# A change to a kernel

A Trainium2 kernel in raw Bass. Each change is traced through the code before it is run; then its result is given, and at the end why.

## The inputs

From the reference program:

~~~python
kernel_name = 'mk_xattn_ffn_d1_seqx_r8_0f091e'
~~~

The reference program's inputs, by name, type and shape:

~~~text
x: float32 [2, 512, 128]
ctx_1024: float32 [2, 77, 128]
mask_Bx1xSxS2_ik1: int32 [2, 1, 512, 77]
L0_xattn_Wv: float32 [8, 8]
L0_xattn_Wk: float32 [8, 8]
L0_xattn_Wq: float32 [8, 8]
L0_xattn_Wo: float32 [128, 128]
L0_xattn_bo: float32 [128]
L0_ffn_router_w: float32 [8, 128]
L0_ffn_w_fc: float32 [8, 512, 128]
L0_ffn_w_proj: float32 [8, 128, 512]
L0_ffn_shared_fc: float32 [512, 128]
L0_ffn_shared_proj: float32 [128, 512]
~~~

## The kernel

This version passes the check below. Parts that the changes do not touch are left out, as marked.

~~~python
from collections import namedtuple
from contextlib import ExitStack
import concourse.bass as bass
from concourse import mybir
F32 = mybir.dt.float32
F32R = mybir.dt.float32r
BF16 = mybir.dt.bfloat16
I32 = mybir.dt.int32
ALU = mybir.AluOpType
ACT = mybir.ActivationFunctionType
AX_X = mybir.AxisListType.X
P = 128
B, S, D = 2, 512, 128
NT = B * S // P
TB = S // P
H, HD = 16, 8
SK = 77
SKP = 80
UH = H // 2
JH = 4
NU = NT * 2
UPB = TB * 2
CH = UH * SKP // P
NE = 8
NN = NE + 1
FF = 512
FT = FF // P
BPN = B * FT
NB = NN * BPN
LAG = 6
LOOP = (3, 2)
TLAG = 3
PNR = 4
WARM = 9
EPS = 1e-5
MASKED = -1e20
SCALE = 1.0 / float(D) ** 0.5
SMALL = 3 * HD
Net = namedtuple("Net", "n half odd")
def net(n):
    return Net(n, n // 2, n % 2)
def following(m):
    return Net(m.n + 1, m.half + 1 if m.odd else m.half, 1 - m.odd)
def preceding(m):
    return Net(m.n - 1, m.half if m.odd else m.half - 1, 1 - m.odd)
def slot_of(m):
    return 1 - m.odd
def known(m):
    return isinstance(m.n, int)
UNITS = [(0, 0), (1, 0), (0, 1), (1, 1)] + [(n, h) for n in range(2, NN) for h in range(B)]
BLOCKS = [(net(n), h, f) for n, h in UNITS for f in range(FT)]
EARLY = 2 * BPN
def number(block):
    m, h, f = block
    if known(m):
        return UNITS.index((m.n, h)) * FT + f
    return BPN * m.n + FT * h + f
def back(block, d):
    m, h, f = block
    if known(m):
        return BLOCKS[number(block) - d]
    q = FT * h + f - d
    return (m, q // FT, q % FT) if q >= 0 else (preceding(m), (q + BPN) // FT, (q + BPN) % FT)
def place(block):
    m, h, f = block
    return number(block) % BPN if known(m) else FT * h + f
def on_pool(block):
    m, h, f = block
    return f == FT - 1 or (known(m) and m.n < 2 and f == 1)
def low_count(block):
    m, h, f = block
    if known(m):
        return sum(on_pool(b) == on_pool(block) for b in BLOCKS[:number(block) + 1])
    early = EARLY // FT
    if on_pool(block):
        return early + 2 * m.n + h + 1
    return 3 * (2 * m.n + h) + f + 1 - early
def xattn_moe(nc, x, ctx_t, mask, small, wo_r, bo, w_all, out):
    ctx = ExitStack()
    with ctx:
        def sb(name, shape, dt):
            return ctx.enter_context(nc.sbuf_tensor(name, shape, dt))
        def sem(name):
            return ctx.enter_context(nc.semaphore(name))
        root_dram = nc.dram_tensor("root_dram", (NE, B * S), F32).ap()
# ... lines 86 to 102 left out
        xn_hi = sb("xn_hi", [P, B, S], F32R)
        xn_lo = sb("xn_lo", [P, B, S], F32R)
# ... lines 105 to 108 left out
        hid_hi = shared[:, 0:BPN * S].rearrange("p (i s) -> p i s", i=BPN)
        hid_lo = shared[:, BPN * S:2 * BPN * S].rearrange("p (i s) -> p i s", i=BPN)
# ... lines 111 to 127 left out
        x2 = sb("x2", [P, NT, D], F32)
        xn2 = sb("xn2", [P, NT, D], F32)
        xn2_t = sb("xn2_t", [P, B, S], F32)
        x2_hi = sb("x2_hi", [P, B, S], F32R)
        x2_lo = sb("x2_lo", [P, B, S], F32R)
# ... lines 133 to 142 left out
        w_raw = sb("w_raw", [P, 2, 2 * FF], F32)
        w_hi = sb("w_hi", [P, 2, 2 * FF], F32R)
        w_lo = sb("w_lo", [P, 2, 2 * FF], F32R)
        root_b = sb("root_b", [P, 2, B, S], F32)
        xs = sb("xs", [P, B, S], F32)
        xs_hi = sb("xs_hi", [P, B, S], F32R)
        xs_lo = sb("xs_lo", [P, B, S], F32R)
# ... lines 150 to 153 left out
        ps = ctx.enter_context(nc.psum_tensor("ps", [P, 8, 512], F32))
        PROB_BANK = (4, 5)
        Y_BANK = (4, 5)
        PV_BANK, MISC_BANK = 6, 7
        ROOT_BANK = (6, 7)
        SPREAD_BANK = (5, 6)
        X_BANK = (6, 7, 4, 5)
# ... lines 161 to 177 left out
        score_done, max_done, sub_done, exp_done, sum_done, rec_done, norm_done = (sem(n) for n in (
            "score_done", "max_done", "sub_done", "exp_done", "sum_done", "rec_done", "norm_done"))
        pt_done, pt_read, pv_half, attn_read, proj_o = (sem(n) for n in (
            "pt_done", "pt_read", "pv_half", "attn_read", "proj_o"))
        x2_done, xt2_done, xn2_read, x2_hi_done, x2_lo_done = (sem(n) for n in (
            "x2_done", "xt2_done", "xn2_read", "x2_hi_done", "x2_lo_done"))
# ... lines 184 to 187 left out
        w_hi_done = [sem("w_hi_done_up"), sem("w_hi_done_down")]
        w_lo_done = [sem("w_lo_done_up"), sem("w_lo_done_down")]
        xs_first_done = sem("xs_first_done")
        xs_done, xs_hi_done, xs_lo_done = sem("xs_done"), sem("xs_hi_done"), sem("xs_lo_done")
        hid_lo_pool_done = sem("hid_lo_pool_done")
        up_done, relu_done, square_done, hid_hi_done, hid_lo_done, down_done = (sem(n) for n in (
            "up_done", "relu_done", "square_done", "hid_hi_done", "hid_lo_done", "down_done"))
        y_read, y_t_done, y_ready = sem("y_read"), sem("y_t_done"), sem("y_ready")
        def at_least(eng, s, n):
            if not isinstance(n, int) or n > 0:
                eng.wait_ge(s, n)
        def heads_of(bank):
            return ps[:, bank, 0:JH * SK].rearrange("p (j k) -> p j k", k=SK)
        def wait_low(eng, b):
            eng.wait_ge(hid_lo_pool_done if on_pool(b) else hid_lo_done, low_count(b))
        def part_of(part):
            return slice(part * FF, (part + 1) * FF)
        UP, DOWN = 0, 1
        def run_networks(eng, network):
            first, pairs = LOOP
            for n in range(2, first):
                network(net(n))
            with eng.Fori(0, pairs) as k:
                network(Net(2 * k + first, k + first // 2, 1))
                network(Net(2 * k + first + 1, k + first // 2 + 1, 0))
            for n in range(first + 2 * pairs, NN):
                network(net(n))
        block = ctx.enter_context(nc.Block())
        @block.sync
        def _(sp):
# ... lines 218 to 226 left out
            sp.dma_start(bo_sb[:, :], bo.partition_broadcast(P)).then_inc(bo_in, 16)
            def load_w(m, part):
                slot = slot_of(m)
                at_least(sp, w_lo_done[part], m.n - 1)
                sp.dma_start(w_raw[:, slot, part_of(part)], w_all[m.n, :, part_of(part)])\
                  .then_inc(w_in[slot][part], 16)
            def load_root(m, h):
                slot = slot_of(m)
                at_least(sp, xs_done, 2 * (m.n - 4) + h + 1)
                sp.dma_start(root_b[:, slot, h, :],
                             root_dram[m.n - 1, h * S:(h + 1) * S].partition_broadcast(P))\
                  .then_inc(root_in[slot][h], 16)
# ... lines 239 to 260 left out
        def _(pool):
            steps = [0]
            def link(ins):
                steps[0] += 1
                ins.then_inc(pool_step, 1)
                pool.wait_ge(pool_step, steps[0])
# ... lines 267 to 276 left out
            def root_inverse(i, which, g):
                pool.wait_ge(var_ready, i + 1)
                pool.tensor_tensor(rstd[:, which, g * TB:(g + 1) * TB], var_eps[:, which, g * TB:(g + 1) * TB],
                                   minus_half[:, :], ALU.pow).then_inc(rstd_ready, 1)
            def mask_to_bias(b):
                pool.wait_ge(mask_in[b], 16)
                pool.tensor_scalar(mask_bias[:, b * TB:(b + 1) * TB, :], mask_sb[:, b * TB:(b + 1) * TB, :],
                                   0.0, MASKED, ALU.is_equal, ALU.mult).then_inc(bias_ready, 1)
# ... lines 285 to 294 left out
            def normalise(k):
                pool.wait_ge(rec_done, k + 1)
                at_least(pool, pt_done, 2 * (k - PNR + 1))
                pool.tensor_tensor(prob_n[:, k % PNR, :, 0:SK], prob[:, k % 2, :, :],
                                   s_rec[:, k % 2, :].unsqueeze(2).broadcast_to([P, UH, SK]),
                                   ALU.mult).then_inc(norm_done, 1)
            def v_blocks(b):
                pool.wait_ge(kv_read, 2)
                pool.tensor_tensor(vblk_t[:, b, :, 0:SK], v_t[:, b, :].unsqueeze(1).broadcast_to([P, H, SK]),
                                   head_mask[:, :].unsqueeze(2).broadcast_to([P, H, SK]),
                                   ALU.mult).then_inc(vblk_t_ready, 1)
            def split_lo(m, part):
                slot, at = slot_of(m), part_of(part)
                pool.wait_ge(w_hi_done[part], m.n + 1)
                pool.tensor_tensor(w_lo[:, slot, at], w_raw[:, slot, at], w_hi[:, slot, at].bitcast(F32),
                                   ALU.subtract).then_inc(w_lo_done[part], 1)
            def key_blocks_low(half):
                pool.wait_ge(kq_split, 2)
                heads = slice(half * UH, half * UH + UH)
                pool.tensor_tensor(kblk_lo[:, 1, heads, :],
                                   kq_lo[:, 1, :].bitcast(F32).unsqueeze(1).broadcast_to([P, UH, SK]),
                                   head_mask[:, heads].unsqueeze(2).broadcast_to([P, UH, SK]), ALU.mult)\
                    .then_inc(kblk_lo1_ready, 1)
# ... lines 318 to 336 left out
            def roots(b):
                pool.wait_ge(top2_done, b + 1)
                link(pool.tensor_tensor(r_w[:, b, :, :], r_w[:, b, :, :], half[:, :, :], ALU.pow))
                link(pool.tensor_tensor(r_term[:, :, :, :], r_sel[:, b, :, :, :],
                                        r_w[:, b, :, :].unsqueeze(3).broadcast_to([P, 2, TB, NE]), ALU.mult))
                pool.tensor_tensor(root[:, b, :, :], r_term[:, 0, :, :], r_term[:, 1, :, :], ALU.add)\
                    .then_inc(root_done, 1)
                pool.wait_ge(root_done, b + 1)
            def scale_x(m, h):
                pool.wait_ge(root_in[slot_of(m)][h], 16 * m.half)
                pool.wait_ge(xs_lo_done, 2 * (m.n - 2) + h + 1)
                pool.tensor_tensor(xs[:, h, :], xn2_t[:, h, :], root_b[:, slot_of(m), h, :], ALU.mult)\
                    .then_inc(xs_done, 1)
            def hid_low(b):
                pool.wait_ge(hid_hi_done, number(b) + 1)
                pool.tensor_tensor(hid_lo[:, place(b), :], hid[:, b[2], :], hid_hi[:, place(b), :].bitcast(F32),
                                   ALU.subtract).then_inc(hid_lo_pool_done, 1)
            roots(0)
            root_inverse(3, 1, 1)
            for i in range(1, EARLY - 1, 2):
                hid_low(BLOCKS[i])
                if i == 7:
                    roots(1)
                if i == 11:
                    scale_x(net(2), 0)
                if i == 13:
                    split_lo(net(2), UP)
                    scale_x(net(2), 1)
            def network(m):
                last = known(m) and m.n == NN - 1
                if not last:
                    scale_x(following(m), 0)
                if not (known(m) and m.n == 2):
                    split_lo(m, DOWN)
                hid_low(back((m, 0, 0), 1))
                if known(m) and m.n == 2:
                    split_lo(m, DOWN)
                if not last:
                    split_lo(following(m), UP)
                    scale_x(following(m), 1)
                hid_low((m, 0, FT - 1))
# ... lines 378 to 380 left out
        def _(act):
# ... lines 382 to 384 left out
            act.wait_ge(kv_done, 1)
            act.activation(k_t[:, :], ps[:, PROB_BANK[0], 0:B * SK], ACT.Copy).then_inc(kv_read, 1)
            act.activation(v_t[:, :, :].rearrange("p b k -> p (b k)"),
                           ps[:, PROB_BANK[0], 256:256 + B * SK], ACT.Copy).then_inc(kv_read, 1)
            for t in range(TB):
                act.wait_ge(xt_done, t + 1)
                act.activation(xn_hi[:, 0, t * P:(t + 1) * P], ps[:, X_BANK[t], 0:P], ACT.Copy)\
                    .then_inc(xn_hi_done, 1)
            def exps(k):
                act.wait_ge(sub_done, k + 1)
                at_least(act, norm_done, k - 1)
                act.activation(prob[:, k % 2, :, :], s_sub[:, k % 2, :, :], ACT.Exp, scale=SCALE)\
                    .then_inc(exp_done, 1)
            def read_transposed(k):
                b, half, qt = k // UPB, k % UPB // TB, k % TB
                if b > 0:
                    act.wait_ge(pv_half, half + 1)
                at = 0
                for i, cnt in enumerate((3, CH - 3)):
                    act.wait_ge(pt_done, 2 * k + i + 1)
                    act.activation(prob_t[:, half, at:at + cnt, qt * P:(qt + 1) * P],
                                   ps[:, PROB_BANK[i], 0:cnt * P].rearrange("p (c q) -> p c q", q=P),
                                   ACT.Copy).then_inc(pt_read, 1)
                    at += cnt
            def read_attn(b):
                act.wait_ge(pv_half, 2 * b + 2)
                if b > 0:
                    act.wait_ge(proj_o, b)
                act.activation(attn_t[:, :], ps[:, PV_BANK, :], ACT.Copy).then_inc(attn_read, 1)
            def read_xn2(b):
                act.wait_ge(xt2_done, TB * (b + 1))
                act.activation(xn2_t[:, b, :], ps[:, MISC_BANK, :], ACT.Copy).then_inc(xn2_read, 1)
            def split_hi(m, part):
                slot, at = slot_of(m), part_of(part)
                act.wait_ge(w_in[slot][part], 16 * (m.half + 1))
                if not known(m) or m.n >= 2:
                    done = (up_done, down_done)[part]
                    act.wait_ge(done, number((net(0), 1, FT - 1)) + 1 if known(m) and m.n == 2 else BPN * (m.n - 1))
                act.activation(w_hi[:, slot, at], w_raw[:, slot, at], ACT.Copy).then_inc(w_hi_done[part], 1)
            def router_exp(b):
                act.wait_ge(logit_read, b + 1)
                act.activation(r_exp[:, b, :, :], r_exp[:, b, :, :], ACT.Exp).then_inc(rexp_done, 1)
            for k in range(NU + TLAG):
# ... lines 428 to 431 left out
                if k == 6:
                    act.wait_ge(xt_done, NT)
                    act.activation(xn_hi[:, 1, :], ps[:, PV_BANK, :], ACT.Copy).then_inc(xn_hi_done, 1)
                if 3 <= k < 8:
                    r = k - 3
# ... lines 437 to 441 left out
                    read_transposed(k - TLAG)
                if k in (8, 9, 10, 11):
                    split_hi(net((k - 8) // 2), k % 2)
                if k == 18:
                    read_xn2(0)
            def relu(b):
                i, f = number(b), b[2]
                act.wait_ge(up_done, i + 1)
                at_least(act, square_done, i - 1)
                act.activation(hid_r[:, f % 2, :], ps[:, f, :], ACT.Relu).then_inc(relu_done, 1)
            def square(b):
                i, f = number(b), b[2]
                act.wait_ge(relu_done, i + 1)
                if not isinstance(i, int) or i >= FT:
                    wait_low(act, back(b, FT))
                act.activation(hid[:, f, :], hid_r[:, f % 2, :], ACT.Square).then_inc(square_done, 1)
            def read_root(b):
                act.wait_ge(root_t_done, b + 1)
                act.activation(root_t[:, b, :], ps[0:TB * NE, ROOT_BANK[b], 0:P], ACT.Copy).then_inc(root_t_read, 1)
            router_exp(0)
            read_attn(1)
            for i in range(EARLY):
                relu(BLOCKS[i])
                if i > 0 and i != FT:
                    square(BLOCKS[i - 1])
                if i == FT - 1:
                    square(BLOCKS[i])
                    read_root(0)
                    read_xn2(1)
                    router_exp(1)
                if i == 11:
                    read_root(1)
                if i == 13:
                    split_hi(net(2), UP)
            def network(m):
                for h in range(B):
                    for f in range(FT):
                        relu((m, h, f))
                        square(back((m, h, f), 1))
                        if known(m) and m.n == 2 and (h, f) == (0, 3):
                            split_hi(m, DOWN)
                        if not (known(m) and m.n == NN - 1):
                            if (h, f) == (0, 1):
                                split_hi(following(m), UP)
                            if (h, f) == (B - 1, FT - 1):
                                split_hi(following(m), DOWN)
            run_networks(act, network)
            square(BLOCKS[NB - 1])
            for h in range(B):
                act.wait_ge(down_done, NB if h else NB - FT)
                act.activation(y_t[:, h, :], ps[:, Y_BANK[h], :], ACT.Copy).then_inc(y_read, 1)
        @block.vector
        def _(dve):
            steps = [0]
            def step(ins):
                steps[0] += 1
                ins.then_inc(dve_step, 1)
            def link(ins):
                step(ins)
                dve.wait_ge(dve_step, steps[0])
            def layer_norm_stats(which, src, g):
                for t in range(g * TB, (g + 1) * TB):
                    last = dve.bn_stats(stats[:, which, t, :], src[:, t, :])
                link(last)
                for t in range(g * TB, (g + 1) * TB):
                    last = dve.bn_aggr(mv[:, which, t, :], stats[:, which, t, :])
                link(last)
                dve.tensor_scalar(var_eps[:, which, g * TB:(g + 1) * TB], mv[:, which, g * TB:(g + 1) * TB, 1],
                                  EPS, None, ALU.add).then_inc(var_ready, 1)
            def layer_norm_apply(i, which, src, dst, g):
                dve.wait_ge(rstd_ready, i + 1)
                for t in range(g * TB, (g + 1) * TB):
                    dve.tensor_scalar(dst[:, t, :], src[:, t, :], mv[:, which, t, 0:1],
                                      rstd[:, which, t:t + 1], ALU.subtract, ALU.mult).then_inc(xn_ready, 1)
# ... lines 516 to 531 left out
            def key_blocks(dst, src, b, half, ready):
                heads = slice(half * UH, half * UH + UH)
                dve.tensor_tensor(dst[:, b, heads, :],
                                  src[:, b, :].bitcast(F32).unsqueeze(1).broadcast_to([P, UH, SK]),
                                  head_mask[:, heads].unsqueeze(2).broadcast_to([P, UH, SK]), ALU.mult)\
                    .then_inc(ready, 1)
# ... lines 538 to 544 left out
            def scores_max(k):
                dve.wait_ge(score_done, k + 1)
                dve.tensor_reduce(s_max[:, k % 2, :].rearrange("p (g j) -> p g j", j=JH),
                                  ps[:, 2 * (k % 2):2 * (k % 2) + 2, 0:JH * SK]
                                  .rearrange("p g (j k) -> p g j k", k=SK), AX_X, ALU.max)\
                    .then_inc(max_done, 1)
            def scores_sub(k):
                dve.wait_ge(max_done, k + 1)
                at_least(dve, exp_done, k - 1)
                dve.tensor_tensor(s_sub[:, k % 2, :, :].rearrange("p (g j) k -> p g j k", j=JH),
                                  ps[:, 2 * (k % 2):2 * (k % 2) + 2, 0:JH * SK]
                                  .rearrange("p g (j k) -> p g j k", k=SK),
                                  s_max[:, k % 2, :].rearrange("p (g j) -> p g j", j=JH).unsqueeze(3)
                                  .broadcast_to([P, 2, JH, SK]), ALU.subtract).then_inc(sub_done, 1)
            def probs_sum(k):
                dve.wait_ge(exp_done, k + 1)
                dve.tensor_reduce(s_sum[:, k % 2, :], prob[:, k % 2, :, :], AX_X, ALU.add).then_inc(sum_done, 1)
            def probs_rec(k):
                dve.wait_ge(sum_done, k + 1)
                at_least(dve, norm_done, k - 1)
                dve.reciprocal(s_rec[:, k % 2, :], s_sum[:, k % 2, :]).then_inc(rec_done, 1)
            def residual(b):
                dve.wait_ge(proj_o, b + 1)
                dve.wait_ge(xbo_ready, 1)
                dve.tensor_tensor(x2[:, b * TB:(b + 1) * TB, :],
                                  ps[:, MISC_BANK, :].rearrange("p (t d) -> p t d", d=D),
                                  x_bo[:, b * TB:(b + 1) * TB, :], ALU.add).then_inc(x2_done, 1)
                dve.wait_ge(x2_done, b + 1)
            def split_x2(b):
                dve.wait_ge(xn2_read, b + 1)
                dve.tensor_copy(x2_hi[:, b, :], xn2_t[:, b, :]).then_inc(x2_hi_done, 1)
                dve.wait_ge(x2_hi_done, b + 1)
                dve.tensor_tensor(x2_lo[:, b, :], xn2_t[:, b, :], x2_hi[:, b, :].bitcast(F32), ALU.subtract)\
                    .then_inc(x2_lo_done, 1)
            for k in range(NU + 1):
                if k < NU:
                    scores_max(k)
# ... lines 582 to 598 left out
                if k == 7:
                    dve.wait_ge(xn_hi_done, TB + 1)
                    dve.tensor_tensor(xn_lo[:, 1, :], ps[:, PV_BANK, :], xn_hi[:, 1, :].bitcast(F32),
                                      ALU.subtract).then_inc(xn_lo_done, 1)
                if k == 16:
                    residual(0)
                    layer_norm_stats(1, x2, 0)
                    layer_norm_apply(2, 1, x2, xn2, 0)
            split_x2(0)
            def router_sub(b):
                dve.wait_ge(logit_done, b + 1)
                logits = ps[:, (MISC_BANK, PV_BANK)[b], 0:TB * NE].rearrange("p (t e) -> p t e", e=NE)
                link(dve.tensor_reduce(r_s[:, 0, :], logits, AX_X, ALU.max))
                dve.tensor_tensor(r_exp[:, b, :, :], logits,
                                  r_s[:, 0, :].unsqueeze(2).broadcast_to([P, TB, NE]), ALU.subtract)\
                    .then_inc(logit_read, 1)
            def over_experts(a):
                return a.unsqueeze(2).broadcast_to([P, TB, NE])
            order = prio[:, :].unsqueeze(1).broadcast_to([P, TB, NE])
            def router_first(b):
                dve.wait_ge(rexp_done, b + 1)
                link(dve.tensor_reduce(r_s[:, 0, :], r_exp[:, b, :, :], AX_X, ALU.add))
                link(dve.reciprocal(r_s[:, 1, :], r_s[:, 0, :]))
                link(dve.tensor_tensor(r_p[:, :, :], r_exp[:, b, :, :], over_experts(r_s[:, 1, :]), ALU.mult))
                link(dve.tensor_reduce(r_s[:, 2, :], r_p[:, :, :], AX_X, ALU.max))
                link(dve.tensor_tensor(r_a[:, :, :], r_p[:, :, :], over_experts(r_s[:, 2, :]), ALU.is_equal))
                link(dve.tensor_tensor(r_a[:, :, :], r_a[:, :, :], order, ALU.mult))
                link(dve.tensor_reduce(r_s[:, 4, :], r_a[:, :, :], AX_X, ALU.max))
            def router_second(b):
                link(dve.tensor_tensor(r_sel[:, b, 0, :, :], r_a[:, :, :], over_experts(r_s[:, 4, :]), ALU.is_equal))
                link(dve.scalar_tensor_tensor(r_a[:, :, :], r_sel[:, b, 0, :, :], -2.0, r_p[:, :, :],
                                              ALU.mult, ALU.add))
                link(dve.tensor_reduce(r_s[:, 3, :], r_a[:, :, :], AX_X, ALU.max))
            def router_weight(b):
                step(dve.tensor_tensor(r_a[:, :, :], r_a[:, :, :], over_experts(r_s[:, 3, :]), ALU.is_equal))
                link(dve.tensor_tensor(r_s[:, 6, :], r_s[:, 2, :], r_s[:, 3, :], ALU.add))
                step(dve.tensor_tensor(r_a[:, :, :], r_a[:, :, :], order, ALU.mult))
                link(dve.tensor_scalar(r_s[:, 6, :], r_s[:, 6, :], 1e-9, None, ALU.max))
                step(dve.tensor_reduce(r_s[:, 5, :], r_a[:, :, :], AX_X, ALU.max))
                link(dve.reciprocal(r_s[:, 7, :], r_s[:, 6, :]))
                step(dve.tensor_tensor(r_sel[:, b, 1, :, :], r_a[:, :, :], over_experts(r_s[:, 5, :]), ALU.is_equal))
                dve.wait_ge(dve_step, steps[0])
                dve.tensor_tensor(r_w[:, b, :, :], r_s[:, 2:4, :],
                                  r_s[:, 7, :].unsqueeze(1).broadcast_to([P, 2, TB]), ALU.mult)\
                   .then_inc(top2_done, 1)
            def hid_high(b):
                i = number(b)
                dve.wait_ge(square_done, i + 1)
                at_least(dve, down_done, i - BPN + 1)
                dve.tensor_copy(hid_hi[:, place(b), :], hid[:, b[2], :]).then_inc(hid_hi_done, 1)
            def hid_low(b):
                dve.wait_ge(hid_hi_done, number(b) + 1)
                dve.tensor_tensor(hid_lo[:, place(b), :], hid[:, b[2], :], hid_hi[:, place(b), :].bitcast(F32),
                                  ALU.subtract).then_inc(hid_lo_done, 1)
            def split_xs(m, h):
                k = 2 * (m.n - 1) + h
                if known(m) and m.n == 1:
                    dve.wait_ge(xs_first_done, h + 1)
                else:
                    dve.wait_ge(xs_done, k - 1)
                    dve.wait_ge(up_done, number((net(1), h, FT - 1)) + 1 if known(m) and m.n == 2
                                else FT * (2 * m.n + h - 1))
                dve.tensor_copy(xs_hi[:, h, :], xs[:, h, :]).then_inc(xs_hi_done, 1)
                dve.wait_ge(xs_hi_done, k + 1)
                dve.tensor_tensor(xs_lo[:, h, :], xs[:, h, :], xs_hi[:, h, :].bitcast(F32), ALU.subtract)\
                    .then_inc(xs_lo_done, 1)
            def scale_x_first(h):
                dve.wait_ge(spread_done, h + 1)
                dve.tensor_tensor(xs[:, h, :], xn2_t[:, h, :], ps[:, SPREAD_BANK[h], :], ALU.mult)\
                    .then_inc(xs_first_done, 1)
                split_xs(net(1), h)
# ... lines 670 to 672 left out
            router_second(0)
            router_weight(0)
            residual(1)
            layer_norm_stats(1, x2, 1)
            scale_x_first(0)
            layer_norm_apply(3, 1, x2, xn2, 1)
            def hidden(b, prev):
                hid_high(b)
                if prev is not None and not on_pool(prev):
                    hid_low(prev)
            for i in range(EARLY):
                hidden(BLOCKS[i], BLOCKS[i - 1] if i else None)
                if i == 3:
                    split_x2(1)
                    router_sub(1)
                if i in (4, 5, 6):
                    (router_first, router_second, router_weight)[i - 4](1)
                if i == 10:
                    scale_x_first(1)
                if i == 13:
                    split_xs(net(2), 0)
            def network(m):
                for h in range(B):
                    for f in range(FT):
                        hidden((m, h, f), back((m, h, f), 1))
                        if known(m) and m.n == 2 and (h, f) == (0, 1):
                            split_xs(m, 1)
                        if f == FT - 1 and not (known(m) and m.n == NN - 1):
                            split_xs(following(m), h)
            run_networks(dve, network)
            for h in range(B):
                dve.wait_ge(y_t_done, h + 1)
                dve.tensor_tensor(y_out[:, h * TB:(h + 1) * TB, :],
                                  ps[:, (PV_BANK, MISC_BANK)[h], :].rearrange("p (t d) -> p t d", d=D),
                                  x2[:, h * TB:(h + 1) * TB, :], ALU.add).then_inc(y_ready, 1)
        @block.tensor
        def _(pe):
            def three(out_ap, w, wl, m, ml, start, stop):
                pe.matmul(out_ap, lhsT=w, rhs=m, start=start, stop=False)
                pe.matmul(out_ap, lhsT=w, rhs=ml, start=False, stop=False)
                return pe.matmul(out_ap, lhsT=wl, rhs=m, start=False, stop=stop)
# ... lines 714 to 718 left out
            def bd_of(i):
                return bd[:, i, :, :].rearrange("p h e -> p (h e)")
            pe.matmul(ps[:, PROB_BANK[0], 0:B * SK], lhsT=bd_of(0), rhs=ctx_sb[:, :], start=True, stop=True)
            pe.matmul(ps[:, PROB_BANK[0], 256:256 + B * SK], lhsT=bd_of(2), rhs=ctx_sb[:, :],
                      start=True, stop=True).then_inc(kv_done, 1)
            pe.wait_ge(kv_read, 1)
            pe.matmul(ps[:, PROB_BANK[1], 0:B * SK], lhsT=bd_of(1), rhs=k_t[:, :],
                      start=True, stop=True).then_inc(kq_done, 1)
            def transpose_x(i, src, g, bank, done):
                for t in range(TB):
                    pe.wait_ge(xn_ready, TB * i + t + 1)
                    pe.transpose(ps[:, bank, t * P:(t + 1) * P], src[:, g * TB + t, :], ident[:, :])\
                        .then_inc(done, 1)
# ... lines 732 to 766 left out
            def transpose_probs(k):
                pe.wait_ge(norm_done, k + 1)
                pe.wait_ge(const_ready, 3)
                at_least(pe, pt_read, 2 * k)
                rows = prob_n[:, k % PNR, :, :].rearrange("p h k -> p (h k)")
                for c in range(CH):
                    i, at = (0, c) if c < 3 else (1, c - 3)
                    ins = pe.transpose(ps[:, PROB_BANK[i], at * P:(at + 1) * P],
                                       rows[:, c * P:(c + 1) * P], ident[:, :])
                    if c in (2, CH - 1):
                        ins.then_inc(pt_done, 1)
            def pv(b, c):
                half = c // CH
                if c % CH == 0:
                    pe.wait_ge(pt_read, 2 * (UPB * b + TB * (half + 1)))
                    pe.wait_ge(vblk_ready, 5)
                    if b > 0 and c == 0:
                        pe.wait_ge(attn_read, b)
                ins = pe.matmul(ps[:, PV_BANK, :], lhsT=vblk[:, b * 2 * CH + c, :],
                                rhs=prob_t[:, half, c % CH, :], start=(c == 0), stop=(c == 2 * CH - 1))
                if c % CH == CH - 1:
                    ins.then_inc(pv_half, 1)
            def project_out(b):
                pe.wait_ge(attn_read, b + 1)
                if b == 0:
                    pe.wait_ge(wo_in, 16)
                    pe.wait_ge(vblk_ready, 5)
                else:
                    pe.wait_ge(logit_read, b)
                for t in range(TB):
                    last = pe.matmul(ps[:, MISC_BANK, t * P:(t + 1) * P], lhsT=attn_t[:, t * P:(t + 1) * P],
                                     rhs=wo_sb[:, 0:D], start=True, stop=True)
                last.then_inc(proj_o, 1)
# ... lines 800 to 835 left out
            def logits(b):
                pe.wait_ge(xn2_read, b + 1)
                if b == 1:
                    pe.wait_ge(root_t_read, 1)
                for t in range(TB):
                    last = pe.matmul(ps[:, (MISC_BANK, PV_BANK)[b], t * NE:(t + 1) * NE], lhsT=xn2_t[:, b, t * P:(t + 1) * P],
                                     rhs=wo_sb[:, D:D + NE], start=True, stop=True)
                last.then_inc(logit_done, 1)
            def transpose_root(b):
                pe.wait_ge(root_done, b + 1)
                if b == 0:
                    pe.wait_ge(attn_read, 2)
                else:
                    pe.wait_ge(xn2_read, 2)
                pe.transpose(ps[0:TB * NE, ROOT_BANK[b], 0:P], root[:, b, :, :].rearrange("p t e -> p (t e)"),
                             ident[:, :]).then_inc(root_t_done, 1)
            def spread_root(b):
                if b == 0:
                    pe.wait_ge(pt_read, 2 * NU)
                else:
                    pe.wait_ge(logit_read, 2)
                pe.wait_ge(root_done, b + 1)
                for t in range(TB):
                    last = pe.transpose(ps[:, SPREAD_BANK[b], t * P:(t + 1) * P],
                                        root[:, b, t, 0:1].broadcast_to([P, P]), ident[:, :])
                last.then_inc(spread_done, 1)
            def up(b):
                m, h, f = b
                i, slot = number(b), slot_of(m)
                first = known(m) and m.n == 0
                if isinstance(i, int) and i < FT:
                    pe.wait_ge(sub_done, NU - 1 + f // 2)
                at_least(pe, relu_done, i - FT + 1)
                if h == 0 and f == 0:
                    pe.wait_ge(w_lo_done[UP], m.n + 1)
                if f == 0:
                    if first:
                        pe.wait_ge(x2_lo_done, h + 1)
                    else:
                        pe.wait_ge(xs_lo_done, 2 * (m.n - 1) + h + 1)
                hi, lo = (x2_hi, x2_lo) if first else (xs_hi, xs_lo)
                w = slice(f * P, (f + 1) * P)
                three(ps[:, f, :], w_hi[:, slot, w], w_lo[:, slot, w], hi[:, h, :], lo[:, h, :], True, True)\
                    .then_inc(up_done, 1)
            def down(b):
                m, h, f = b
                slot, at = slot_of(m), place(b)
                if known(m) and m.n == 0 and f == 0:
                    if h == 0:
                        pe.wait_ge(pt_read, 2 * NU)
                    else:
                        pe.wait_ge(xs_first_done, 1)
                if h == 0 and f == 0:
                    pe.wait_ge(w_lo_done[DOWN], m.n + 1)
                wait_low(pe, b)
                w = slice(FF + f * P, FF + (f + 1) * P)
                three(ps[:, Y_BANK[h], :], w_hi[:, slot, w], w_lo[:, slot, w], hid_hi[:, at, :], hid_lo[:, at, :],
                      known(m) and m.n == 0 and f == 0, known(m) and m.n == NN - 1 and f == FT - 1)\
                    .then_inc(down_done, 1)
            pv(1, CH)
            logits(0)
            for c in range(CH + 1, 2 * CH):
                pv(1, c)
            for i in range(EARLY):
                up(BLOCKS[i])
                if i >= LAG:
                    down(BLOCKS[i - LAG])
                if i == 1:
                    project_out(1)
                if i == 3:
                    spread_root(0)
                    transpose_root(0)
                if i == 5:
                    pe.wait_ge(x2_done, 2)
                    transpose_x(3, xn2, 1, MISC_BANK, xt2_done)
                if i == 6:
                    logits(1)
                if i == 9:
                    spread_root(1)
                    transpose_root(1)
            def network(m):
                for h in range(B):
                    for f in range(FT):
                        up((m, h, f))
                        down(back((m, h, f), LAG))
# ... lines 921 to 929 left out
def kernel(x, ctx_1024, mask_Bx1xSxS2_ik1, L0_xattn_Wv, L0_xattn_Wk, L0_xattn_Wq, L0_xattn_Wo, L0_xattn_bo,
# ... lines 931 to 935 left out
    down = np.concatenate([np.asarray(L0_ffn_shared_proj)[None], np.asarray(L0_ffn_w_proj)])
    down = down.reshape(NN, D, FT, P).transpose(0, 3, 2, 1).reshape(NN, P, FF)
# ... lines 938 to 949 left out
    for name, a in arrays.items():
        arrays[name] = a = np.ascontiguousarray(a)
        args.append(nc.dram_tensor(name, a.shape, mybir.dt.from_np(a.dtype), kind="ExternalInput").ap())
    args.append(nc.dram_tensor("out", (B * S, D), F32, kind="ExternalOutput").ap())
# ... lines 954 to 957 left out
~~~

## The check

Each version is built for the chip and then run in the instruction-level simulator with its race detector on. The run must end, and the outputs must be finite and agree with the reference within bounds. A version can fail by a data race, a semaphore race, a deadlock, NaN or inf, wrong values, a read of memory that it has not written, or a refusal by the build. The simulator fills memory that was never written with NaN and refuses most reads of bytes that still belong to an earlier tile.

## Change 1, to the kernel above

~~~diff
--- before.py
+++ after.py
@@ -28,7 +28,7 @@
 BPN = B * FT
 NB = NN * BPN
 LAG = 6
-LOOP = (3, 2)
+LOOP = (4, 2)
 TLAG = 3
 PNR = 4
 WARM = 9
@@ -47,9 +47,9 @@
     return 1 - m.odd
 def known(m):
     return isinstance(m.n, int)
-UNITS = [(0, 0), (1, 0), (0, 1), (1, 1)] + [(n, h) for n in range(2, NN) for h in range(B)]
+UNITS = [(0, 0), (1, 0), (0, 1), (2, 0), (1, 1), (2, 1)] + [(n, h) for n in range(3, NN) for h in range(B)]
 BLOCKS = [(net(n), h, f) for n, h in UNITS for f in range(FT)]
-EARLY = 2 * BPN
+EARLY = 3 * BPN
 def number(block):
     m, h, f = block
     if known(m):
@@ -66,7 +66,7 @@
     return number(block) % BPN if known(m) else FT * h + f
 def on_pool(block):
     m, h, f = block
-    return f == FT - 1 or (known(m) and m.n < 2 and f == 1)
+    return f == FT - 1 or (known(m) and BPN * m.n < EARLY and f == 1)
 def low_count(block):
     m, h, f = block
     if known(m):
@@ -75,6 +75,8 @@
     if on_pool(block):
         return early + 2 * m.n + h + 1
     return 3 * (2 * m.n + h) + f + 1 - early
+def xs_number(m, h):
+    return 2 * h + m.n - 1 if known(m) and m.n < 3 else 2 * (m.n - 1) + h
 def xattn_moe(nc, x, ctx_t, mask, small, wo_r, bo, w_all, out):
     ctx = ExitStack()
     with ctx:
@@ -143,6 +145,8 @@
         w_raw = sb("w_raw", [P, 2, 2 * FF], F32)
         w_hi = sb("w_hi", [P, 2, 2 * FF], F32R)
         w_lo = sb("w_lo", [P, 2, 2 * FF], F32R)
+        w_hi_2 = xn_hi[:, :, :].rearrange("p b s -> p (b s)")
+        w_lo_2 = xn_lo[:, :, :].rearrange("p b s -> p (b s)")
         root_b = sb("root_b", [P, 2, B, S], F32)
         xs = sb("xs", [P, B, S], F32)
         xs_hi = sb("xs_hi", [P, B, S], F32R)
@@ -203,13 +207,21 @@
         def part_of(part):
             return slice(part * FF, (part + 1) * FF)
         UP, DOWN = 0, 1
+        def split_weights(m):
+            if known(m) and m.n == 2:
+                return w_hi_2, w_lo_2
+            return w_hi[:, slot_of(m), :], w_lo[:, slot_of(m), :]
+        def split_input(m, h):
+            if known(m) and (m.n == 0 or (m.n, h) == (1, 1)):
+                return x2_hi[:, h if m.n == 0 else 0, :], x2_lo[:, h if m.n == 0 else 0, :]
+            return xs_hi[:, h, :], xs_lo[:, h, :]
         def run_networks(eng, network):
             first, pairs = LOOP
-            for n in range(2, first):
+            for n in range(3, first):
                 network(net(n))
             with eng.Fori(0, pairs) as k:
-                network(Net(2 * k + first, k + first // 2, 1))
-                network(Net(2 * k + first + 1, k + first // 2 + 1, 0))
+                network(Net(2 * k + first, k + first // 2, 0))
+                network(Net(2 * k + first + 1, k + first // 2, 1))
             for n in range(first + 2 * pairs, NN):
                 network(net(n))
         block = ctx.enter_context(nc.Block())
@@ -304,9 +316,10 @@
                                    head_mask[:, :].unsqueeze(2).broadcast_to([P, H, SK]),
                                    ALU.mult).then_inc(vblk_t_ready, 1)
             def split_lo(m, part):
-                slot, at = slot_of(m), part_of(part)
+                at = part_of(part)
+                hi, lo = split_weights(m)
                 pool.wait_ge(w_hi_done[part], m.n + 1)
-                pool.tensor_tensor(w_lo[:, slot, at], w_raw[:, slot, at], w_hi[:, slot, at].bitcast(F32),
+                pool.tensor_tensor(lo[:, at], w_raw[:, slot_of(m), at], hi[:, at].bitcast(F32),
                                    ALU.subtract).then_inc(w_lo_done[part], 1)
             def key_blocks_low(half):
                 pool.wait_ge(kq_split, 2)
@@ -344,32 +357,45 @@
                 pool.wait_ge(root_done, b + 1)
             def scale_x(m, h):
                 pool.wait_ge(root_in[slot_of(m)][h], 16 * m.half)
-                pool.wait_ge(xs_lo_done, 2 * (m.n - 2) + h + 1)
+                pool.wait_ge(xs_lo_done, xs_number(preceding(m), h) + 1)
                 pool.tensor_tensor(xs[:, h, :], xn2_t[:, h, :], root_b[:, slot_of(m), h, :], ALU.mult)\
                     .then_inc(xs_done, 1)
             def hid_low(b):
                 pool.wait_ge(hid_hi_done, number(b) + 1)
                 pool.tensor_tensor(hid_lo[:, place(b), :], hid[:, b[2], :], hid_hi[:, place(b), :].bitcast(F32),
                                    ALU.subtract).then_inc(hid_lo_pool_done, 1)
+            def x2_low(b):
+                pool.wait_ge(x2_hi_done, b + 1)
+                pool.tensor_tensor(x2_lo[:, b, :], xn2_t[:, b, :], x2_hi[:, b, :].bitcast(F32), ALU.subtract)\
+                    .then_inc(x2_lo_done, 1)
+            x2_low(0)
+            split_lo(net(2), UP)
+            split_lo(net(2), DOWN)
             roots(0)
             root_inverse(3, 1, 1)
             for i in range(1, EARLY - 1, 2):
                 hid_low(BLOCKS[i])
-                if i == 7:
+                if i == 3:
+                    scale_x(net(2), 0)
+                    x2_low(1)
+                if i == 9:
                     roots(1)
-                if i == 11:
-                    scale_x(net(2), 0)
-                if i == 13:
-                    split_lo(net(2), UP)
+                if i == 15:
                     scale_x(net(2), 1)
+                if i == 17:
+                    scale_x(net(3), 0)
+                if i == 19:
+                    split_lo(net(3), UP)
+            scale_x(net(3), 1)
             def network(m):
                 last = known(m) and m.n == NN - 1
+                early = known(m) and m.n == 3
                 if not last:
                     scale_x(following(m), 0)
-                if not (known(m) and m.n == 2):
+                if not early:
                     split_lo(m, DOWN)
                 hid_low(back((m, 0, 0), 1))
-                if known(m) and m.n == 2:
+                if early:
                     split_lo(m, DOWN)
                 if not last:
                     split_lo(following(m), UP)
@@ -414,13 +440,18 @@
             def read_xn2(b):
                 act.wait_ge(xt2_done, TB * (b + 1))
                 act.activation(xn2_t[:, b, :], ps[:, MISC_BANK, :], ACT.Copy).then_inc(xn2_read, 1)
+                act.wait_ge(xn2_read, b + 1)
+                act.activation(x2_hi[:, b, :], xn2_t[:, b, :], ACT.Copy).then_inc(x2_hi_done, 1)
             def split_hi(m, part):
                 slot, at = slot_of(m), part_of(part)
                 act.wait_ge(w_in[slot][part], 16 * (m.half + 1))
-                if not known(m) or m.n >= 2:
-                    done = (up_done, down_done)[part]
-                    act.wait_ge(done, number((net(0), 1, FT - 1)) + 1 if known(m) and m.n == 2 else BPN * (m.n - 1))
-                act.activation(w_hi[:, slot, at], w_raw[:, slot, at], ACT.Copy).then_inc(w_hi_done[part], 1)
+                if known(m) and m.n == 2:
+                    act.wait_ge(score_done, NU)
+                elif not known(m) or m.n > 2:
+                    before = preceding(preceding(m))
+                    act.wait_ge((up_done, down_done)[part], number((before, B - 1, FT - 1)) + 1)
+                act.activation(split_weights(m)[0][:, at], w_raw[:, slot, at], ACT.Copy)\
+                    .then_inc(w_hi_done[part], 1)
             def router_exp(b):
                 act.wait_ge(logit_read, b + 1)
                 act.activation(r_exp[:, b, :, :], r_exp[:, b, :, :], ACT.Exp).then_inc(rexp_done, 1)
@@ -442,6 +473,8 @@
                     read_transposed(k - TLAG)
                 if k in (8, 9, 10, 11):
                     split_hi(net((k - 8) // 2), k % 2)
+                if k in (16, 17):
+                    split_hi(net(2), k % 2)
                 if k == 18:
                     read_xn2(0)
             def relu(b):
@@ -462,23 +495,25 @@
             read_attn(1)
             for i in range(EARLY):
                 relu(BLOCKS[i])
-                if i > 0 and i != FT:
+                if i not in (0, 4, 8):
                     square(BLOCKS[i - 1])
-                if i == FT - 1:
+                if i in (3, 7):
                     square(BLOCKS[i])
+                if i == 3:
                     read_root(0)
+                if i == 7:
                     read_xn2(1)
                     router_exp(1)
-                if i == 11:
+                if i == 15:
                     read_root(1)
-                if i == 13:
-                    split_hi(net(2), UP)
+                if i == 20:
+                    split_hi(net(3), UP)
             def network(m):
                 for h in range(B):
                     for f in range(FT):
                         relu((m, h, f))
                         square(back((m, h, f), 1))
-                        if known(m) and m.n == 2 and (h, f) == (0, 3):
+                        if known(m) and m.n == 3 and (h, f) == (0, 3):
                             split_hi(m, DOWN)
                         if not (known(m) and m.n == NN - 1):
                             if (h, f) == (0, 1):
@@ -570,12 +605,6 @@
                                   ps[:, MISC_BANK, :].rearrange("p (t d) -> p t d", d=D),
                                   x_bo[:, b * TB:(b + 1) * TB, :], ALU.add).then_inc(x2_done, 1)
                 dve.wait_ge(x2_done, b + 1)
-            def split_x2(b):
-                dve.wait_ge(xn2_read, b + 1)
-                dve.tensor_copy(x2_hi[:, b, :], xn2_t[:, b, :]).then_inc(x2_hi_done, 1)
-                dve.wait_ge(x2_hi_done, b + 1)
-                dve.tensor_tensor(x2_lo[:, b, :], xn2_t[:, b, :], x2_hi[:, b, :].bitcast(F32), ALU.subtract)\
-                    .then_inc(x2_lo_done, 1)
             for k in range(NU + 1):
                 if k < NU:
                     scores_max(k)
@@ -604,7 +633,6 @@
                     residual(0)
                     layer_norm_stats(1, x2, 0)
                     layer_norm_apply(2, 1, x2, xn2, 0)
-            split_x2(0)
             def router_sub(b):
                 dve.wait_ge(logit_done, b + 1)
                 logits = ps[:, (MISC_BANK, PV_BANK)[b], 0:TB * NE].rearrange("p (t e) -> p t e", e=NE)
@@ -651,16 +679,18 @@
                 dve.tensor_tensor(hid_lo[:, place(b), :], hid[:, b[2], :], hid_hi[:, place(b), :].bitcast(F32),
                                   ALU.subtract).then_inc(hid_lo_done, 1)
             def split_xs(m, h):
-                k = 2 * (m.n - 1) + h
                 if known(m) and m.n == 1:
                     dve.wait_ge(xs_first_done, h + 1)
                 else:
-                    dve.wait_ge(xs_done, k - 1)
-                    dve.wait_ge(up_done, number((net(1), h, FT - 1)) + 1 if known(m) and m.n == 2
-                                else FT * (2 * m.n + h - 1))
-                dve.tensor_copy(xs_hi[:, h, :], xs[:, h, :]).then_inc(xs_hi_done, 1)
-                dve.wait_ge(xs_hi_done, k + 1)
-                dve.tensor_tensor(xs_lo[:, h, :], xs[:, h, :], xs_hi[:, h, :].bitcast(F32), ALU.subtract)\
+                    dve.wait_ge(xs_done, 2 * (m.n - 2) + h + 1)
+                if known(m) and (m.n, h) == (1, 1):
+                    dve.wait_ge(up_done, number((net(0), 0, FT - 1)) + 1)
+                elif not (known(m) and (m.n == 1 or (m.n, h) == (2, 1))):
+                    dve.wait_ge(up_done, number((preceding(m), h, FT - 1)) + 1)
+                hi, lo = split_input(m, h)
+                dve.tensor_copy(hi, xs[:, h, :]).then_inc(xs_hi_done, 1)
+                dve.wait_ge(xs_hi_done, xs_number(m, h) + 1)
+                dve.tensor_tensor(lo, xs[:, h, :], hi.bitcast(F32), ALU.subtract)\
                     .then_inc(xs_lo_done, 1)
             def scale_x_first(h):
                 dve.wait_ge(spread_done, h + 1)
@@ -673,30 +703,34 @@
             router_second(0)
             router_weight(0)
             residual(1)
-            layer_norm_stats(1, x2, 1)
-            scale_x_first(0)
-            layer_norm_apply(3, 1, x2, xn2, 1)
             def hidden(b, prev):
                 hid_high(b)
                 if prev is not None and not on_pool(prev):
                     hid_low(prev)
             for i in range(EARLY):
                 hidden(BLOCKS[i], BLOCKS[i - 1] if i else None)
+                if i == 1:
+                    scale_x_first(0)
                 if i == 3:
-                    split_x2(1)
+                    layer_norm_stats(1, x2, 1)
+                    layer_norm_apply(3, 1, x2, xn2, 1)
+                if i == 7:
+                    split_xs(net(2), 0)
                     router_sub(1)
-                if i in (4, 5, 6):
-                    (router_first, router_second, router_weight)[i - 4](1)
-                if i == 10:
+                if i in (8, 9, 10):
+                    (router_first, router_second, router_weight)[i - 8](1)
+                if i == 14:
                     scale_x_first(1)
-                if i == 13:
-                    split_xs(net(2), 0)
+                if i == 17:
+                    split_xs(net(2), 1)
+                if i == 21:
+                    split_xs(net(3), 0)
+                if i == 23:
+                    split_xs(net(3), 1)
             def network(m):
                 for h in range(B):
                     for f in range(FT):
                         hidden((m, h, f), back((m, h, f), 1))
-                        if known(m) and m.n == 2 and (h, f) == (0, 1):
-                            split_xs(m, 1)
                         if f == FT - 1 and not (known(m) and m.n == NN - 1):
                             split_xs(following(m), h)
             run_networks(dve, network)
@@ -861,25 +895,27 @@
                 last.then_inc(spread_done, 1)
             def up(b):
                 m, h, f = b
-                i, slot = number(b), slot_of(m)
+                i = number(b)
                 first = known(m) and m.n == 0
                 if isinstance(i, int) and i < FT:
                     pe.wait_ge(sub_done, NU - 1 + f // 2)
                 at_least(pe, relu_done, i - FT + 1)
+                w_h, w_l = split_weights(m)
                 if h == 0 and f == 0:
                     pe.wait_ge(w_lo_done[UP], m.n + 1)
                 if f == 0:
                     if first:
                         pe.wait_ge(x2_lo_done, h + 1)
                     else:
-                        pe.wait_ge(xs_lo_done, 2 * (m.n - 1) + h + 1)
-                hi, lo = (x2_hi, x2_lo) if first else (xs_hi, xs_lo)
+                        pe.wait_ge(xs_lo_done, xs_number(m, h) + 1)
+                hi, lo = split_input(m, h)
                 w = slice(f * P, (f + 1) * P)
-                three(ps[:, f, :], w_hi[:, slot, w], w_lo[:, slot, w], hi[:, h, :], lo[:, h, :], True, True)\
+                three(ps[:, f, :], w_h[:, w], w_l[:, w], hi, lo, True, True)\
                     .then_inc(up_done, 1)
             def down(b):
                 m, h, f = b
-                slot, at = slot_of(m), place(b)
+                at = place(b)
+                w_h, w_l = split_weights(m)
                 if known(m) and m.n == 0 and f == 0:
                     if h == 0:
                         pe.wait_ge(pt_read, 2 * NU)
@@ -889,7 +925,7 @@
                     pe.wait_ge(w_lo_done[DOWN], m.n + 1)
                 wait_low(pe, b)
                 w = slice(FF + f * P, FF + (f + 1) * P)
-                three(ps[:, Y_BANK[h], :], w_hi[:, slot, w], w_lo[:, slot, w], hid_hi[:, at, :], hid_lo[:, at, :],
+                three(ps[:, Y_BANK[h], :], w_h[:, w], w_l[:, w], hid_hi[:, at, :], hid_lo[:, at, :],
                       known(m) and m.n == 0 and f == 0, known(m) and m.n == NN - 1 and f == FT - 1)\
                     .then_inc(down_done, 1)
             pv(1, CH)
@@ -898,19 +934,22 @@
                 pv(1, c)
             for i in range(EARLY):
                 up(BLOCKS[i])
-                if i >= LAG:
-                    down(BLOCKS[i - LAG])
                 if i == 1:
                     project_out(1)
                 if i == 3:
                     spread_root(0)
                     transpose_root(0)
-                if i == 5:
+                    down(BLOCKS[0])
+                if i in (4, 5):
+                    down(BLOCKS[i - 3])
+                if i == 7:
                     pe.wait_ge(x2_done, 2)
                     transpose_x(3, xn2, 1, MISC_BANK, xt2_done)
-                if i == 6:
+                    down(BLOCKS[3])
                     logits(1)
-                if i == 9:
+                if i >= 10:
+                    down(BLOCKS[i - LAG])
+                if i == 14:
                     spread_root(1)
                     transpose_root(1)
             def network(m):
~~~

### Trace

1. The diff, in order.
- LOOP becomes (4, 2); UNITS starts (0,0),(1,0),(0,1),(2,0),(1,1),(2,1); EARLY is 24; `on_pool` covers n<3; `xs_number` is new.
- `w_hi_2`/`w_lo_2` alias `xn_hi`/`xn_lo` ([P, 1024] F32R each).
- `split_weights` and `split_input` are new, the latter putting net 1 half 1 into `x2_hi/x2_lo[:, 0]`; loop parities swap.
- Pool: `split_lo`, `scale_x`, `x2_low`, a new early order.
- Act: `read_xn2` also writes `x2_hi`; `split_hi` has new waits; net 2 is split at k=16,17.
- DVE: `split_x2` goes, `split_xs` waits change, early order moves.
- PE: `up`/`down` operands and early order change.

2. Numbering. Blocks 0-3 are (0,0), 4-7 (1,0), 8-11 (0,1), 12-15 (2,0), 16-19 (1,1), 20-23 (2,1), 24-27 (3,0). For n≥3, 8n+4h+f matches the UNITS index. Loop nets are 4..7 with first=4: half = k+2, odd 0, then 1; net 5 half is 2. Correct. Net 3 runs before and net 8 after. `back` of a symbolic (4,0,0) by 6 gives q=-6, hence (3, 0, 2), which is number 26=32-6. Correct.

3. `low_count`. EARLY//FT=6. Pool blocks early are f=1 and f=3, 12 in all. For (3,0,3) the known sum is 13; the formula gives 6+6+0+1=13. DVE for (3,0,0): 12 early plus 1 =13; the formula gives 18+1-6=13. They agree.

4. `place`: number%8. Blocks 0-7 take slots 0-7, block 8 slot 0. `hid_high` waits `down_done` i-7, so slot reuse is ordered if downs run in block order. The PE early order is 0 at i=3, 1,2 at 4,5, 3 at 7, then i=10 gives down 4, up to i=23 giving 17. It is sequential. After EARLY, network 3 starts with back 6 =18. No gap.

5. Does delaying downs deadlock? At i=8, `hid_high(8)` needs down_done≥1. `up(i)` needs relu i-3. Down 3 at i=7 follows `transpose_x`, needing xn_ready from DVE's layer norm after hidden(3), whose rstd comes from Pool's `root_inverse(3)`.

6. Pool start: x2_low(0), split_lo(2,UP), split_lo(2,DOWN), roots(0), root_inverse, hid_low(1). roots(0) needs top2_done, from DVE `router_weight(0)` before the early loop. root_inverse(3) waits var_ready≥4, which DVE raises in `layer_norm_stats(1,x2,1)`. That now sits after hidden(3). DVE must first finish hidden(0..3): `hid_high(3)` needs square_done 4, and no Pool `hid_low`. `hid_low(prev)` for 0 and 2 is DVE's own. At i=1 `scale_x_first(0)` needs spread_done 1, which PE issues after up(3).

7. Can square 3 arrive by then? Act: relu(0), relu(1), square(0), relu(2), square(1), relu(3), square(2), square(3). relu waits up_done and square_done; squares for i<4 need no low. PE up(0..3) then `spread_root(0)` needs root_done 1, from Pool roots(0) before root_inverse. Then `project_out(1)` at i=1 needs attn_read 2 and logit_read 1. Act `read_attn(1)` precedes relu. DVE residual(1) needs proj_o 2, issued after up(1), which needs x2_lo_done 1 from Pool. DVE residual(1) completes before hidden(0). Fine. hidden(2), (3), then stats raise var_ready 4, Pool continues with hid_low(1). Then the DVE apply needs rstd_ready 4. PE down(0) waits DVE low 1: hid_low(0) ran in hidden(1). No cycle.

8. PE i=4: up(4) needs xs_lo_done xs_number(1,0)+1=1 and w_lo_done[UP]≥2. DVE made xs at i=1. down(1) needs pool low 1. i=5: down(2), `hid_low(2)` in hidden(3). Act after square(3): read_root(0) waits root_t_done. Relu 4: up_done 5. square(4) occurs at i=5, waiting on low of block 0. Good. Bank 4 and 5: down(0) opens Y_BANK[0]=4 with start after `spread_root(0)` in bank 5; `down` of (0,1,0), block 8, at i=14 waits xs_first_done 1 before starting bank 5. Good.

9. PE i=7: transpose_x into bank 7, then down 3 needing Pool low 2. Pool after hid_low(1), i=3: hid_low(3), then scale_x(net 2, 0) waits root_in[slot 1][0]≥16 and xs_lo_done≥1. Then x2_low(1) waits x2_hi_done 2, from Act i=7 `read_xn2(1)`, after xt2_done. Down 3 needs only hid_low(3), ahead. root_in for net 2 needs root_dram row 1 from read_root, and half 0 only needs read_root(0). The sync lines are left out, as the DMA order is. logits(1) waits xn2_read 2 and root_t_read 1; both arrive. `router_exp(1)` on Act waits logit_read 2, from DVE router_sub(1) after hidden(7) and split_xs(2,0). hidden(7) needs square 7, and Act squares 7 before read_xn2(1). square(7) waits low of 3. split_xs(2,0) waits xs_done 1 and up_done number(1,0,3)+1=8. Fine. DVE logits reads bank 6 for b=1. Good.

10. Is bank 7 free at transposing? `transpose_x` writes it after residual(1) read (x2_done 2) and `read_root(1)` uses ROOT_BANK 7 at i=14, after xn2_read 2. `transpose_root(0)` bank 6 is read before logits(1). spread_root(1) bank 6 waits logit_read 2. Ordered.

11. PE i=8: up(8) waits x2_lo_done 2. Pool x2_low(1) follows scale_x(2,0); fine. i=12: up(12) needs xs number(2,0)=1, +1=2: DVE split_xs(2,0) came second. (1,1) gives 2, (2,1) 3, (3,0) 4: the order at DVE i=7,14,17,21,23 matches.

12. At i=14 `scale_x_first(1)` needs spread_done 2, PE after up(14); roots(1) sits after Pool hid_low(9) and needs top2_done 2 from DVE i=10. hidden(11),(12) need low of 7, 8: earlier. PE down(8) at i=14 comes before spread_root(1): it needs DVE low 8 and xs_first_done 1. Pool after roots(1): hid_low(11), 13, 15, then scale_x(2,1). up(14) needs relu 11. hidden(13) `hid_high` needs down 6, at PE i=12; hidden(14) needs down 7, issued at i=13. The relu and the downs precede spread_root(1). Fine.

13. Writes of split_input(1,1) into x2 slot 0: reader up(0,0) ended, up_done≥4. `x2_low(0)` also reads x2_hi[0], and completed before up. `scale_x_first(1)` writes xs[:,1] first; scale_x(2,1) waits xs_lo_done≥xs_number(1,1)+1=3. DVE split (2,1) waits xs_done 2; it writes xs_hi[:,1], never read before. split_xs(3,0) at i=21: xs_done 3, up_done number(2,0,3)+1=16. scale_x(3,0) waits xs_lo 2. split_xs(3,1) at i=23 waits up_done 24 and xs_done 4; Pool scale_x(3,1) follows hid_low(21), and waits root_in[0][1]≥16 and xs_lo_done≥4. hid_low(23) follows in network(3). DVE's i=23 does not need it, no cycle.

14. Root buffers: load_root(m,h) waits xs_done 2(m.n-4)+h+1; for n=4, xs_done 1 when h=0. The xs_done order is (2,0),(2,1),(3,0),(3,1), consistent. scale_x(3,h): half=1, 16. Good.

15. Weights. w_raw slot of net 2 is slot 1: load waits w_lo_done≥1 (net 0 lo). Net 3: w_lo_done≥2. Pool w_lo order per part is nets 0,1,2,3. Act w_hi to net 2 aliases xn_hi: waits score_done NU=16. Its loads of net 0's w_raw precede. Readers of xn_hi: query/score matmuls and DVE's xn_lo subtraction; score_done 16 follows the matmuls on them if scores consume xn directly (lines left out: scores). w_lo_2 on xn_lo is written after w_hi_done 3, hence after score_done 16 too. xn_lo's DVE writes fed those matmuls.

16. Does Act's wait on score_done 16 at k=16 deadlock? exps(15) needs sub 15 and PE scores(15) need earlier transposes; Act at k=16 has yet to issue read_transposed(13..15)? The call order sits `read_transposed(k-TLAG)` before split_hi, so at k=16 it has done 13. Scores(15) need only sub_done 14 banks; likely issued before. Act k=15 already exp'd 15, meaning score_done 16 held. Closed: `exps(15)` waits sub_done 16, after max, after score_done 16.

17. Net 3 UP hi at Act i=20 overwrites w_hi slot 0, net 1's (slot_of odd 1 is 0). It waits up_done number((1,1,3))+1=20; PE up(19) precedes. w_lo slot 0 is guarded by w_hi. DOWN for net 3 in network (0,3): waits down_done number(1,1,3)+1=20, PE down(19) at step 25; fine. Act has relu'd 27 by then, and up(27) follows down(20). Pool network(3): scale_x(4,0) first waits xs_lo_done 5 and root_in; then hid_low(23), split_lo(3,DOWN). Net 4 UP at (3;0,1): before=2, up_done 24. It writes w_hi slot 1, last used by net 0 (done); fine. Net 4 DOWN: down_done 24. Symbolic: before is n-2, number=8n-16+7, +1 = 8(n-1), equal to the old.

18. Net 4 w_raw slot 1 load waits w_lo_done≥3, so net 2's raw is consumed. w_in half 2→16*3 for n=4: slot 1 loads are nets 0,2,4; correct. Is net 2's load issued before Act's k=16? Sync order is left out; net 2's load needs only w_lo_done≥1, raised by Pool split_lo(0), unseen in the omitted Pool lines. If that ran after k=16 on Pool, it would still proceed. But Sync could queue net 2's load behind load_root waits: load_root(1+..) depends on read_root, later than Act's k=16. Old code needed w_in of net 2 only at i=13, while root loads for net 2 half 0 were needed by Pool at i=11. The Sync order is unchanged in the diff, so a load of net 2 behind the root_t store would hang Act at k=16. The lines are left out; this stays open. Typically weight loads come before the root store.

19. x2_hi on Act from xn2_t, fp32r rounding by Copy as elsewhere. For b=0 at k=18, PE needs w/xn2; Pool x2_low(0) waits it. Pool reads SBUF only. y accumulates net 2 DOWN from w_lo_2, waited w_lo_done[DOWN]≥3. `down` waits only for h==0,f==0; (2,0) precedes (2,1). Good.

20. Aliased `xn_hi`: does a later user write it? The last write is at k=6 on Act. The aliases are F32R and hold 1024 columns = 2*FF. Good.

21. relu waits square i-1 (`square_done, i-1`): at i=4, needs 3; done. At i=8, needs 7: square(7) done at i=7. At i=24, network's square(back) is 23. Fine. square(4): `wait_low` of back(4)=block 0. Good.

22. Weighing: every printed wait closes. The riskiest access is the Act write into `w_hi_2`, closed by `act.wait_ge(score_done, NU)`; the residue is the unseen Sync order. A pass is forecast.

Verdict before the run: it passes the check (chance of passing: 77 in 100).

### Result

The version passed the check.

## Why change 1 passed

A near version deadlocked:

~~~text
DeadlockException: Deadlock detected!
simulate(): machine quiescent with 43 timeline(s) still parked — deadlock:
  core 0 I-1463: parked on SemWait { wait: SyncWait { sync_type: semaphore, id: 180, ant_name: Some("square_done"), wait_mode: sem_ge_imm, wait_value: Some(20), wait_reg: None }, receive_overhead_ns: 11 }
  core 0 I-2369: parked on SemWait { wait: SyncWait { sync_type: semaphore, id: 176, ant_name: Some("xs_lo_done"), wait_mode: sem_ge_imm, wait_value: Some(4), wait_reg: None }, receive_overhead_ns: 29 }
~~~

From that version to this one:

~~~diff
--- before.py
+++ after.py
@@ -212,4 +212,8 @@
                 return w_hi_2, w_lo_2
             return w_hi[:, slot_of(m), :], w_lo[:, slot_of(m), :]
+        def split_input(m, h):
+            if known(m) and (m.n == 0 or (m.n, h) == (1, 1)):
+                return x2_hi[:, h if m.n == 0 else 0, :], x2_lo[:, h if m.n == 0 else 0, :]
+            return xs_hi[:, h, :], xs_lo[:, h, :]
         def run_networks(eng, network):
             first, pairs = LOOP
@@ -680,8 +684,12 @@
                 else:
                     dve.wait_ge(xs_done, 2 * (m.n - 2) + h + 1)
+                if known(m) and (m.n, h) == (1, 1):
+                    dve.wait_ge(up_done, number((net(0), 0, FT - 1)) + 1)
+                elif not (known(m) and (m.n == 1 or (m.n, h) == (2, 1))):
                     dve.wait_ge(up_done, number((preceding(m), h, FT - 1)) + 1)
-                dve.tensor_copy(xs_hi[:, h, :], xs[:, h, :]).then_inc(xs_hi_done, 1)
+                hi, lo = split_input(m, h)
+                dve.tensor_copy(hi, xs[:, h, :]).then_inc(xs_hi_done, 1)
                 dve.wait_ge(xs_hi_done, xs_number(m, h) + 1)
-                dve.tensor_tensor(xs_lo[:, h, :], xs[:, h, :], xs_hi[:, h, :].bitcast(F32), ALU.subtract)\
+                dve.tensor_tensor(lo, xs[:, h, :], hi.bitcast(F32), ALU.subtract)\
                     .then_inc(xs_lo_done, 1)
             def scale_x_first(h):
@@ -714,5 +722,5 @@
                 if i == 14:
                     scale_x_first(1)
-                if i == 19:
+                if i == 17:
                     split_xs(net(2), 1)
                 if i == 21:
@@ -901,7 +909,7 @@
                     else:
                         pe.wait_ge(xs_lo_done, xs_number(m, h) + 1)
-                hi, lo = (x2_hi, x2_lo) if first else (xs_hi, xs_lo)
+                hi, lo = split_input(m, h)
                 w = slice(f * P, (f + 1) * P)
-                three(ps[:, f, :], w_h[:, w], w_l[:, w], hi[:, h, :], lo[:, h, :], True, True)\
+                three(ps[:, f, :], w_h[:, w], w_l[:, w], hi, lo, True, True)\
                     .then_inc(up_done, 1)
             def down(b):
~~~

The place that decides is where DVE calls `split_xs(net(2), 1)`. Block 20 is (2,1,0), and `up(20)` waits `xs_lo_done` for `xs_number` 3, plus 1: 4. That call gives the fourth increment.

Act issues `square(BLOCKS[i - 1])` after `relu(BLOCKS[i])`, so square 19 stands behind relu 20, which waits `up_done` 21, that is, `up(20)` itself. `hid_high` of block 19 waits `square_done` 20.

In the near version the call stood under `if i == 19:`, after `hidden(19)`. DVE waited for `square_done` 20, Act for `up(20)`, and PE for `xs_lo_done` 4: a cycle. The message prints exactly these two waits, `square_done` at 20 and `xs_lo_done` at 4; that the parked engines are DVE and PE follows from the code.

`if i == 17:` breaks it. `hidden(17)` needs square 17, behind relu 18 and `up(18)`, and `up(18)` has f=2, so it has no `xs_lo_done` wait. The inputs also arrive: `xs_done` 2 comes from `scale_x(net(2), 1)` after Pool's `hid_low(BLOCKS[15])`, once `scale_x_first(1)` at i=14 has raised `xs_lo_done` to 3. The rule comes from the code: a wait on one in-order queue must not need work that waits on that queue's own later instructions.

On a chip. No chip run of this version is shown, and a pass in the simulator leaves that open.

The trace in hindsight. The forecast was right, but no step closes the loop in which the near version deadlocked. Step 11 lists i=17 and checks only the numbering; step 13 checks that call's data waits, not Act's square lag; step 22 ranks the `w_hi_2` write as riskiest instead.

Step 12 is false: "hid_high needs down 6, at PE i=12" and "needs down 7, issued at i=13". `down_done` 6 comes from `down(BLOCKS[5])` at i=11, and 7 from `down(BLOCKS[6])` at i=12; its conclusion survives. Step 10 names the wrong call: at i=14 it is PE's `transpose_root(1)` that writes bank 7 and waits `xn2_read` 2, while Act's `read_root(1)` stands under `if i == 15:`; the order it finds holds.

Step 15 and step 16 lean on left-out score lines, and step 18 on the left-out sync order. The passing run settles these for the simulator: no hang and no reported race.

To carry over. When blocks are reordered across engines, check that each input split is issued before its engine waits on a result that another engine emits only after the block needing that split. Here the square of block i-1 trails the relu of block i, so a split for block 20 placed after `hidden(19)` closes a cycle.
